# A change to a kernel

A Trainium2 kernel in raw Bass. Each change is traced through the code before it is run; then its result is given, and at the end why.

## The inputs

From the reference program:

~~~python
kernel_name = 'mk_gps_d2_gnn_r16_f355c3'
~~~

The reference program's inputs, by name, type and shape:

~~~text
x: float32 [625, 768]
src: int32 [10000]
dst: int32 [10000]
edge_type_3: int32 [10000]
node_type_3: int32 [625]
L0_gnn_node_emb: float32 [3, 128]
L0_gnn_w_rel1: float32 [3, 896, 896]
L0_gnn_w_root1: float32 [896, 896]
L0_gnn_b1: float32 [896]
L0_gnn_w_rel2: float32 [3, 896, 768]
L0_gnn_w_root2: float32 [896, 768]
L0_gnn_b2: float32 [768]
L0_gnn_w_rel3: float32 [3, 768, 768]
L0_gnn_w_root3: float32 [768, 768]
L0_gnn_b3: float32 [768]
L0_mix_W_qkv: float32 [768, 2304]
L0_mix_b_qkv: float32 [2304]
L0_mix_W_proj: float32 [768, 768]
L0_mix_b_proj: float32 [768]
L0_mix_random_features: float32 [256, 64]
L0_ffn_w_fc: float32 [192, 768]
L0_ffn_b_fc: float32 [192]
L0_ffn_w_proj: float32 [768, 192]
L0_ffn_b_proj: float32 [768]
L0_ffn_alpha_e: float32 [3]
L0_ffn_alpha_r: float32 [3]
L1_gnn_W: float32 [768, 768]
L1_gnn_b: float32 [768]
L1_mix_W_qkv: float32 [768, 2304]
L1_mix_W_proj: float32 [768, 768]
L1_mix_b_proj: float32 [768]
L1_mix_gamma: float32 [768]
L1_mix_beta: float32 [768]
L1_mix_random_features: float32 [256, 64]
L1_ffn_Wg_s: float32 [1, 768, 1536]
L1_ffn_Wu_s: float32 [1, 768, 1536]
L1_ffn_Wd_s: float32 [1, 1536, 768]
L1_ffn_Wg_r: float32 [8, 768, 1536]
L1_ffn_Wu_r: float32 [8, 768, 1536]
L1_ffn_Wd_r: float32 [8, 1536, 768]
L1_ffn_W_router: float32 [768, 8]
L1_ffn_expert_bias: float32 [8]
~~~

## The kernel

This version passes the check below. Parts that the changes do not touch are left out, as marked.

~~~python
from contextlib import ExitStack
import numpy as np
import concourse.bass as bass
from concourse import mybir
F32 = mybir.dt.float32
F32R = mybir.dt.float32r
BF16 = mybir.dt.bfloat16
F16 = mybir.dt.float16
I32 = mybir.dt.int32
U32 = mybir.dt.uint32
ALU = mybir.AluOpType
ACT = mybir.ActivationFunctionType
AX = mybir.AxisListType
P = 128
NODES = 625
TT = (NODES + P - 1) // P
TS = [min(P, NODES - P * t) for t in range(TT)]
ROWS = [(t, 0, P) for t in range(TT - 1)] + [(TT - 1, 0, 112), (TT - 1, 112, TS[TT - 1])]
HN = 314
NT = 2 * HN
D = 768
KD = D // P
# ... lines 23 to 29 left out
HEADS = 12
PAIRS = HEADS // 2
DH = 64
VW = 2 * DH + 2
MF = 256
# ... lines 35 to 39 left out
WE_MIX, WE_GNN, WE_MOE = KD * 256, K1 * 256, KD * 384
RING_SLOTS = 2
# ... lines 42 to 54 left out
class Stream:
    def __init__(self, ring, chunks):
        self.ring, self.chunks, self.base = ring, chunks, len(ring.parts)
        ring.parts += [len(parts) for _, _, parts in chunks]
# ... lines 59 to 62 left out
    def views(self, n):
        kt, cols, _ = self.chunks[n]
        slot = (self.base + n) % RING_SLOTS
        return [b[:, slot, 0:kt * cols].rearrange("p (k c) -> p k c", c=cols) for b in (self.ring.hi, self.ring.lo)]
def load_chunk(sp, st, n):
    g, ring = st.base + n, st.ring
    kt, cols, parts = st.chunks[n]
    if g >= RING_SLOTS:
        sp.wait_ge(ring.lo_done, g - RING_SLOTS + 1)
    dst = ring.raw[:, g % RING_SLOTS, 0:kt * cols].rearrange("p (k c) -> p k c", c=cols)
    for c0, c1, src in parts:
        sp.dma_start(dst[:, :, c0:c1], src).then_inc(ring.loaded[g % RING_SLOTS], 16)
# ... lines 75 to 77 left out
def stream_loads(sp, st, first=RING_SLOTS):
    for n in range(first, len(st.chunks)):
# ... lines 80 to 82 left out
def ring_high(act, st, n):
    if n == len(st.chunks):
        act.wait_ge(*st.freed[n - RING_SLOTS])
        return ring_high(act, st.next, 0)
    if n >= RING_SLOTS:
        act.wait_ge(*st.freed[n - RING_SLOTS])
    g, ring = st.base + n, st.ring
    size = st.chunks[n][0] * st.chunks[n][1]
    act.wait_ge(ring.loaded[g % RING_SLOTS], ring.landed(g))
    act.activation(ring.hi[:, g % RING_SLOTS, 0:size], ring.raw[:, g % RING_SLOTS, 0:size], ACT.Copy).then_inc(ring.hi_done, 1)
def ring_low(dve, st, n):
    if n == len(st.chunks):
        return ring_low(dve, st.next, 0)
    g, ring = st.base + n, st.ring
    size = st.chunks[n][0] * st.chunks[n][1]
    raw, hi, lo = [b[:, g % RING_SLOTS, 0:size] for b in (ring.raw, ring.hi, ring.lo)]
    dve.wait_ge(ring.hi_done, g + 1)
    dve.tensor_tensor(lo, raw, hi.bitcast(F32), ALU.subtract).then_inc(ring.lo_done, 1)
# ... lines 101 to 105 left out
def attend_chunks(w_qkv):
    pw = weight_view(w_qkv)
    chunks = {}
    for c, n in enumerate(V_CHUNK):
        chunks[n] = (KD, 256, [(0, 256, pw[:, :, 2 * D + c * 256:2 * D + (c + 1) * 256])])
    for p, n in enumerate(PAIR_CHUNK):
        chunks[n] = (KD, 256, [(0, P, pw[:, :, p * P:(p + 1) * P]), (P, 2 * P, pw[:, :, D + p * P:D + (p + 1) * P])])
    return [chunks[n] for n in range(len(chunks))]
# ... lines 114 to 117 left out
def rgcn_chunks(w_rel, w_root):
    d_in, d_out = w_root.shape
    sides, chunks = (w_rel[0], w_rel[1], w_rel[2], w_root), []
    for c, w in column_cuts(d_out):
        for group in (sides[0:2], sides[2:4]) if w == P else [(m,) for m in sides]:
            chunks.append((d_in // P, w * len(group),
                           [(w * i, w * (i + 1), weight_view(m)[:, :, c:c + w]) for i, m in enumerate(group)]))
    return chunks
def split_product(pe, out, lhs, rhs, first, last):
    for i, (a, b) in enumerate(((0, 0), (0, 1), (1, 0))):
        mm = pe.matmul(out, lhs[a], rhs[b], start=(first and i == 0), stop=(last and i == 2))
    return mm
def split_product_wide(pe, bank_pair, lhs, rhs, first, last):
    for i, (a, b) in enumerate(((0, 0), (0, 1), (1, 0))):
# ... lines 132 to 166 left out
    link(dve.tensor_tensor(k.rstd[:], k.rstd[:], k.tmp5[:], ALU.mult))
VALUE_LEADS = (0, 1, 2, 7, 3)
LEAD_CHUNKS = 4
def phase_attend(k, name, second, rf=None):
    FUNC = ACT.Exp if second else ACT.Relu
    KV_SCALE = 1.0 / MF if second else 1.0 / (DH * MF)
# ... lines 173 to 179 stand in the diff
        rfin = early[:, 1024:1024 + 2 * DH].rearrange("p (a d) -> p a d", a=2) if second else k.features_in
        qk = k.sb(f"{name}_qk", [P, 2, 2, NT], F32R)
        phik = k.sb(f"{name}_phik", [P, TT, 2, 512], F32R)
        phiq = k.sb(f"{name}_phiq", [P, 4, 2, NT], F32R)
        at_f = feature_major(k.a)
        kv = k.sb(f"{name}_kv", [P, 2, 4, P], F32R)
# ... lines 186 to 191 stand in the diff
            sqf = scratch[:, 2 * NT:4 * NT].rearrange("p (a n) -> p a n", a=2)
            den = scratch[:, 4 * NT:5 * NT]
            sq = k.sb(f"{name}_sq", [P, 2, 2, NT], F32R)
            nh = k.sb(f"{name}_nh", [P, 512], F32R)
            tiny = k.sb(f"{name}_tiny", [P, 1], F32)
            k.x_dram = k.nc.dram_tensor("x_dram", (NODES, D), F32).ap()
        else:
            bv, bq, bp = k.v_bias, k.qk_bias, k.out_bias
# ... lines 200 to 206 stand in the diff
        block = ctx.enter_context(k.nc.Block())
        KEYS, QUERIES = 1, 0
        qk_pair = {KEYS: k.pair[1], QUERIES: k.pair[2]}
        def qk_count(p, a):
            return 2 * p + (1 if a == KEYS else 2)
        def key_bank(t):
            return k.banks[6 + t % 2][0:TS[t], 0:512]
# ... lines 214 to 219 stand in the diff
        def own(hd):
            return slice(hd * DH, (hd + 1) * DH)
        def other(hd):
            return slice((1 - hd) * DH, (2 - hd) * DH)
        def num_pair(hd):
            return k.pair[0] if hd == 0 else k.pair[3 if second else 1]
# ... lines 226 to 232 left out
        def _(pool):
            k.clear_last(pool)
            def square_low(p):
                for a in (KEYS, QUERIES):
                    pool.wait_ge(s["sq_hi"], qk_count(p, a))
                    if p >= 1:
                        if a == KEYS:
                            pool.wait_ge(s["pk_mm"], TT * p)
                        else:
                            pool.wait_ge(s["pq_mm"], 4 * p)
# ... lines 243 to 248 left out
        def _(pe):
            def values(c):
                pe.wait_ge(*st.split(V_CHUNK[c]))
                wh = st.views(V_CHUNK[c])
                for t in range(TT):
                    i = c * TT + t
                    if second and i < TT - 1:
                        continue
# ... lines 257 to 267 left out
            def project_unit(p, u):
                if p == PAIRS:
                    return
                a, j = (KEYS, QUERIES)[u // KD], u % KD
                n = PAIR_CHUNK[p]
                if u == 0:
                    pe.wait_ge(*st.split(n))
                    if p >= 2 and second:
                        pe.wait_ge(s["kv_f"], p - 1)
                    elif p >= 2:
                        pe.wait_ge(s["num_f"], 2 * (p - 2) + 1)
                mm = split_product_wide(pe, qk_pair[a], [w[:, j, a * P:(a + 1) * P] for w in st.views(n)],
                                        lambda b, h: k.xt[:, j, b, h * HN:(h + 1) * HN], j == 0, j == KD - 1)
                if j == KD - 1:
                    mm.then_inc(s["qk_mm"], 1)
            def features_k(p):
                pe.wait_ge(s["qk_lo"], qk_count(p, KEYS))
                for t in range(TT):
# ... lines 286 to 288 left out
                    if t < 2 and p >= 1:
                        pe.wait_ge(s["pq_hi"] if second else s["pq_lo"], 4 * p)
                        if second:
                            pe.wait_ge(s["den_f"], 2 * p - 1)
                            pe.wait_ge(s["num_f"], 2 * p - 1)
# ... lines 294 to 298 left out
                    for hd in range(2):
                        out = key_bank(t)[:, hd * MF:(hd + 1) * MF]
# ... lines 301 to 304 left out
                    project_unit(p + 1, t)
                project_unit(p + 1, TT)
            def features_q(p):
                for m in range(4):
                    i = p * 4 + m
                    if m == 0:
# ... lines 311 to 313 left out
                        elif second:
                            pe.wait_ge(s["den_f"], 2 * p)
                            pe.wait_ge(s["num_f"], 2 * p)
                        else:
                            pe.wait_ge(s["num_f"], 2 * p)
                    if m == 1:
                        pe.wait_ge(s["pk_hi"] if second else s["pk_lo"], TT * (p + 1))
                    if m >= 2:
                        pe.wait_ge(s["pq_hi"] if second else s["pq_lo"], i - 1)
                    pair = query_pair(m)
                    hd, e = divmod(m, 2)
                    for a in range(2):
                        for h in range(2):
                            mm = pe.matmul(pair[:, h, 0:HN], rf2[:, a, e * P:(e + 1) * P],
                                           qk[:, QUERIES, hd, h * HN:(h + 1) * HN],
                                           start=(a == 0), stop=(a == 1 and not second))
                    if second:
                        if m == 0:
                            pe.wait_ge(s["sq_lo"], qk_count(p, QUERIES))
                        for a in range(2):
                            for h in range(2):
                                mm = pe.matmul(pair[:, h, 0:HN], nh[:, m * P:(m + 1) * P],
                                               sq[:, QUERIES, a, h * HN:(h + 1) * HN], start=False, stop=(a == 1))
                    mm.then_inc(s["pq_mm"], 1)
                    if second and m < 3:
                        project_unit(p + 1, KD + m)
# ... lines 340 to 351 stand in the diff
                        for a in range(2):
                            mm = pe.matmul(kv_bank(hd)[:, e, :], phik[0:TS[t], t, a, m * P:(m + 1) * P],
                                           vt[0:TS[t], t, 2 * p + hd, :], start=(t == 0 and a == 0),
# ... lines 355 to 363 stand in the diff
                                                    lambda b, h: phiq[:, m, b, h * HN:(h + 1) * HN],
                                                    m == 2 * hd, m == 2 * hd + 1)
                            continue
                        for b in range(2):
                            for h in range(2):
                                mm = pe.matmul(num_pair(hd)[:, h, 0:HN], kv[:, 0, m, :], phiq[:, m, b, h * HN:(h + 1) * HN],
                                               start=(m == 2 * hd and b == 0), stop=(m == 2 * hd + 1 and b == 1))
                    mm.then_inc(s["at_mm"], 1)
# ... lines 372 to 377 left out
            for a in range(2):
                mm = pe.transpose(k.banks[7][0:DH, a * P:(a + 1) * P], rfin[:, a, :], k.ident[:])
            mm.then_inc(s["rf_turned"], 1)
            for u in range(2 * KD):
                project_unit(0, u)
            values(2)
            pe.wait_ge(s["rf_ready"], 1)
            for p in range(PAIRS):
# ... lines 386 to 393 stand in the diff
            if second:
                act.dma_start(rfin, rf.rearrange("(a p) d -> p a d", p=P)).then_inc(s["rf_in"], 16)
            def v_high(i):
                c, t = divmod(i, TT)
                dst = vt[0:TS[t], t, 4 * c:4 * c + 4, 0:DH]
# ... lines 399 to 404 left out
                act.activation(dst, src.rearrange("p (h d) -> p h d", d=DH), ACT.Copy).then_inc(s["v_hi"], 1)
            def qk_high(p, a, heads=(0, 1)):
                act.wait_ge(s["qk_mm"], qk_count(p, a))
                if p >= 1:
                    if a == KEYS:
                        act.wait_ge(s["pk_mm"], TT * p)
                    else:
                        act.wait_ge(s["pq_mm"], 4 * p)
                for hd in heads:
                    src, dst = qk_pair[a][own(hd), :, 0:HN], halves(qk[own(hd), a, hd, :])
                    if second:
                        ins = act.activation(dst, src, ACT.Copy)
                    else:
                        ins = act.activation(dst, src, ACT.Identity, bias=bq[own(hd), a * PAIRS + p:a * PAIRS + p + 1])
# ... lines 419 to 428 left out
            if not second:
                ring_high(act, st, 1)
            for i in range(2 * TT):
                v_high(i)
                if i % TT == TT - 1:
                    ring_high(act, st, 2 + i // TT)
# ... lines 435 to 438 left out
            if second:
# ... lines 440 to 443 left out
                ring_high(act, st, 4)
            else:
                ring_high(act, st, 4)
                v_high(2 * TT)
                v_high(2 * TT + 1)
            for i in range(2 * TT + 2, 3 * TT):
                v_high(i)
            for p in range(PAIRS):
                for t in range(TT):
# ... lines 453 to 459 stand in the diff
                        elif p >= 1:
                            act.wait_ge(s["pq_lo"], 4 * p)
                        act.activation(pf[0:TS[t], t % 2, 0:512], key_bank(t), FUNC).then_inc(s["pk_f"], 1)
                    act.activation(phik[0:TS[t], t, 0, :], key_bank(t), FUNC).then_inc(s["pk_hi"], 1)
                    if not second and p >= 1 and t in (1, 2):
# ... lines 465 to 467 left out
                for m in range(4):
                    i = p * 4 + m
                    src = query_pair(m)[:, :, 0:HN]
                    act.wait_ge(s["pq_mm"], i + 1)
                    if p >= 1 and m == 0:
                        act.wait_ge(s["at_mm"], 2 * p)
                    if second:
                        if m >= 2:
                            act.wait_ge(s["pq_lo"], i - 1)
                        else:
                            act.wait_ge(s["pk_lo"], TT * (p + 1))
                        act.activation(halves(pf[:, m % 2, :]), src, FUNC).then_inc(s["pq_f"], 1)
                    act.activation(halves(phiq[:, m, 0, :]), src, FUNC).then_inc(s["pq_hi"], 1)
                    if m == 0 and p + 1 < PAIRS and not second:
# ... lines 482 to 503 stand in the diff
                    if p >= 1:
                        act.wait_ge(s["at_out"], p)
                    for n, hd in enumerate((1, 0)):
                        act.wait_ge(s["at_mm"], 2 * p + n + 1)
                        act.activation(halves(den[own(hd), :]), num_pair(hd)[other(hd), :, 0:HN], ACT.Identity,
                                       bias=tiny[other(hd), 0:1]).then_inc(s["den_f"], 1)
                    if p + 1 < PAIRS:
                        squares(p + 1, QUERIES)
                else:
                    for n, hd in enumerate((1, 0)):
                        act.wait_ge(s["at_mm"], 2 * p + n + 1)
                        act.activation(halves(at_f[own(hd), p, :]), num_pair(hd)[other(hd), :, 0:HN], ACT.Copy)\
                            .then_inc(s["at_out"], 1)
# ... lines 517 to 536 stand in the diff
                dve.tensor_tensor(dst, src.rearrange("p (h d) -> p h d", d=DH), hi, ALU.subtract).then_inc(s["v_lo"], 1)
            def values(c):
                for i in range(c * TT, (c + 1) * TT):
                    t = i - c * TT
                    if not second:
                        dve.wait_ge(s["v_mm"], i + 1)
# ... lines 543 to 552 left out
            def qk_low(p, a, heads=(0, 1)):
                for hd in heads:
                    dve.wait_ge(s["qk_hi"], 2 * qk_count(p, a) - 1 + hd)
                    src, hi = qk_pair[a][own(hd), :, 0:HN], halves(qk[own(hd), a, hd, :].bitcast(F32))
                    lo = halves(qk[other(hd), a, hd, :])
                    if second:
                        ins = dve.tensor_tensor(lo, src, hi, ALU.subtract)
                    else:
                        ins = dve.scalar_tensor_tensor(lo, src, bq[own(hd), a * PAIRS + p:a * PAIRS + p + 1], hi,
# ... lines 562 to 564 left out
            def normalise(p):
                dve.wait_ge(s["num_f"], 2 * p + 2)
                dve.tensor_tensor(at_f[:, p, :], at_f[:, p, :], den, ALU.mult).then_inc(s["at_out"], 1)
            if not second:
                ring_low(dve, st, 1)
            values(0)
            ring_low(dve, st, 2)
            values(1)
            ring_low(dve, st, 3)
            dve.wait_ge(s["rf_turned"], 1)
            for hd in range(2):
                ins = dve.tensor_copy(rff[own(hd), :], k.banks[7][0:DH, 0:MF])
# ... lines 577 to 582 left out
            if second:
                v_low(2 * TT)
                v_low(2 * TT + 1)
                ring_low(dve, st, 4)
                for i in range(2 * TT + 2, 3 * TT):
                    v_low(i)
            else:
                ring_low(dve, st, 4)
                values(2)
            for p in range(PAIRS):
                for t in range(TT):
                    dve.wait_ge(s["pk_hi"], p * TT + t + 1)
                    hi = phik[0:TS[t], t, 0, :].bitcast(F32)
                    if second:
                        ins = dve.tensor_tensor(phik[0:TS[t], t, 1, :], pf[0:TS[t], t % 2, 0:512], hi, ALU.subtract)
                    else:
                        ins = dve.scalar_tensor_tensor(phik[0:TS[t], t, 1, :], key_bank(t), 0.0, hi, ALU.max, ALU.subtract)
                    ins.then_inc(s["pk_lo"], 1)
                    if second and p >= 1 and t < 4:
                        quarter = den[:, t * (NT // 4):(t + 1) * (NT // 4)]
                        if t == 0:
                            dve.wait_ge(s["den_f"], 2 * p)
# ... lines 605 to 613 left out
                for m in range(4):
                    dve.wait_ge(s["pq_hi"], p * 4 + m + 1)
                    hi = phiq[:, m, 0, :].bitcast(F32)
                    if second:
                        ins = dve.tensor_tensor(phiq[:, m, 1, :], pf[:, m % 2, :], hi, ALU.subtract)
                    else:
                        ins = dve.scalar_tensor_tensor(halves(phiq[:, m, 1, :]), query_pair(m)[:, :, 0:HN], 0.0, halves(hi),
                                                       ALU.max, ALU.subtract)
# ... lines 622 to 652 stand in the diff
                    at_part = halves(at_f[own(hd), p, :])
                    dve.wait_ge(s["at_out"], 2 * p + n + 1)
                    dve.tensor_tensor(at_part, num_pair(hd)[own(hd), :, 0:HN], at_part, ALU.add).then_inc(s["num_f"], 1)
                if second:
                    for n, hd in enumerate((1, 0)):
                        dve.wait_ge(s["at_mm"], 2 * p + n + 1)
                        dve.tensor_copy(halves(at_f[own(hd), p, :]), num_pair(hd)[own(hd), :, 0:HN]).then_inc(s["num_f"], 1)
# ... lines 660 to 667 left out
def phase_project(k, name, src, dst, edge_type, node_emb, node_type):
    flat = k.psum[:].rearrange("p b n -> p (b n)")
    with ExitStack() as ctx:
        k.begin(ctx)
        st = k.streams[name]
# ... lines 673 to 685 left out
        own = k.sb("own_type", [P, 1], F32)
        spare = k.a[:].rearrange("p t d -> p (t d)")
        cuts = np.cumsum([0, RELS * ET, 2 * (STEPS + 1), ET, STEPS + 1, STEPS, SW, NT, NT]).tolist()
        part = [slice(a, b) for a, b in zip(cuts, cuts[1:])]
# ... lines 690 to 711 left out
        def _(sp):
# ... lines 713 to 724 left out
            for i, e in enumerate((src, dst, edge_type)):
# ... lines 726 to 731 left out
        def _(pool):
            k.clear_last(pool)
            pool.iota(own[:], [[0, 1]], base=0, channel_multiplier=1,
# ... lines 735 to 738 left out
        def _(pe):
            def check():
                pe.wait_ge(s["ones_r"], 1)
                pe.wait_ge(s["decoded"], TT)
                for r in range(RELS):
                    for u in range(TT):
                        for h in range(2):
                            pe.matmul(k.pair[0][:, h, 0:HN], k.ones[:], k.C[:, r, u, h * HN:(h + 1) * HN],
# ... lines 747 to 773 left out
            for c in range(3):
                pe.wait_ge(*st.split(c))
                wh = st.views(c)
                for t in range(TT):
                    i = c * TT + t
                    if i < PROJ_BANKS:
                        continue
# ... lines 781 to 795 left out
            for t in range(TT):
                for h in range(2):
                    mm = pe.matmul(k.pair[2][:, h, 0:HN], k.ones[:], k.C[:, 0, t, h * HN:(h + 1) * HN],
                                   start=(t == 0), stop=(t == TT - 1))
        @block.scalar
        def _(act):
            for t in range(KD):
                act.activation(at[:, t, 0, :], at_f[:, t, :], ACT.Copy).then_inc(s["t_hi"], 1)
            ring_high(act, st, 1)
# ... lines 805 to 808 left out
            for t in range(TT):
# ... lines 810 to 812 left out
                act.activation(quot[:, t % 2, :], raw[:, t % 2, :], ACT.Identity, bias=shift[:, 0:1],
                               scale=1.0 / BASE).then_inc(s["quot"], 1)
# ... lines 815 to 817 left out
                act.activation(quot2[:, t % 2, :], upper[:, t % 2, :], ACT.Identity, bias=shift[:, 0:1],
                               scale=1.0 / BASE).then_inc(s["quot2"], 1)
                if t == 2:
                    ring_high(act, st, 2)
# ... lines 822 to 825 left out
            ring_high(act, st, 3)
        @block.vector
        def _(dve):
# ... lines 829 to 857 left out
            def type_rows():
                dve.wait_ge(s["own_made"], 1)
                for g in range(1, 4):
                    rows = slice(32 * g, 32 * (g + 1))
                    ins = dve.tensor_scalar(own[rows, :], own[rows, :], -32.0 * g, None, ALU.add)
# ... lines 863 to 865 left out
                dve.tensor_scalar(k.kind_rows[:, 0:NODES], type_f, own[:, 0:1], None, ALU.is_equal)
# ... lines 867 to 884 left out
            def steps_to_take():
# ... lines 886 to 888 left out
                link(dve.tensor_reduce(b, k.pair[0][:, :, 0:HN], AX.XY, ALU.add))
# ... lines 890 to 900 left out
            def count_again():
                steps_to_take()
                dve.memset(checks[:, 1:2], 0.0).then_inc(s["added"], TT + 1)
                hot_rows(slice(0, 1))
# ... lines 905 to 924 left out
            ring_low(dve, st, 1)
            for step in range(EARLY):
                decode(step)
            for i in range(3 * TT):
# ... lines 929 to 938 left out
                if i in (TT, 2 * TT):
                    ring_low(dve, st, 1 + i // TT)
# ... lines 941 to 948 left out
BASE = 256
# ... lines 950 to 986 left out
def phase_start(k, src, dst, edge_type, b_qkv, b_proj, rf):
    flat = k.psum[:].rearrange("p b n -> p (b n)")
    with ExitStack() as ctx:
# ... lines 990 to 1015 left out
        def _(sp):
            for i, e in enumerate((src, dst, edge_type)):
# ... lines 1018 to 1031 left out
        def _(pool):
# ... lines 1033 to 1039 left out
            pool.memset(k.ident[:], 0.0).then_inc(s["consts"], 1)
            pool.wait_ge(s["consts"], 1)
            pool.affine_select(out=k.ident[:], in_=k.ident[:], compare_op=ALU.not_equal, fill=1.0, base=0,
                               pattern=[[-1, P]], channel_multiplier=1).then_inc(s["consts"], 1)
        @block.vector
        def _(dve):
# ... lines 1046 to 1051 left out
            def strips(g):
                at = slice(g * GROUP, (g + 1) * GROUP)
# ... lines 1054 to 1056 left out
            def low(i):
                t, j0, j1 = X_TURNS[i]
                dve.wait_ge(s["hi_done"], i + 1)
                at = slice(t * P, t * P + TS[t])
# ... lines 1061 to 1095 left out
            ring_low(dve, k.streams["m0"], 0)
# ... lines 1097 to 1107 left out
        def _(act):
            def hot(n):
# ... lines 1110 to 1114 left out
                act.activation(src_hot[:, n % UNROLL, :], away[:, i % 2, :], ACT.Relu, bias=weight[:, 0, n:n + 1],
                               scale=minus[:, 1, n:n + 1]).then_inc(s["act_hot"], 1)
# ... lines 1117 to 1125 left out
            ring_high(act, k.streams["m0"], 0)
# ... lines 1127 to 1139 left out
        def _(pe):
            def turn(i):
# ... lines 1142 to 1147 left out
                for j in range(j0, j1):
                    mm = pe.transpose(k.banks[7][:, (j - j0) * P:(j - j0) * P + TS[t]], xn[0:TS[t], t, j * P:(j + 1) * P],
                                      k.ident[0:TS[t], 0:TS[t]])
# ... lines 1151 to 1156 left out
            for i in range(3):
                mm = pe.transpose(edges_t[:, i, :], edges_r[:, i, :], k.ident[0:ET, 0:ET])
# ... lines 1159 to 1177 left out
def rgcn_plan(d_out):
    cuts, jobs, chunk_of, y_of, y_jobs = column_cuts(d_out), [], {}, {}, []
    chunks = 0
    for c, (_, w) in enumerate(cuts):
        groups = [(0, 1), (2, 3)] if w == P else [(0,), (1,), (2,), (3,)]
        for group in groups:
            for i, r in enumerate(group):
                chunk_of[c, r] = (chunks, i * w)
            rels = [r for r in group if r < RELS]
            if rels:
                for i, r in enumerate(rels):
                    y_of[c, r] = (len(y_jobs), i * w)
                y_jobs.append((c, rels))
            chunks += 1
# ... lines 1192 to 1203 left out
def phase_rgcn(k, name, h_in, h_out, d_in, d_out, bias, layer, led=0):
# ... lines 1205 to 1208 left out
    with ExitStack() as ctx:
        k.begin(ctx)
        st = k.streams[name]
# ... lines 1212 to 1235 left out
        for job in jobs:
            n = chunk_of[job[1], job[2]][0]
            if job[0] != "G" and n not in seen:
                seen.add(n)
                if layer == 0 and n + 1 < len(st.chunks):
                    begins[job] = n + 1
        ends = {chunk_of[c, r][0]: (kind, c, r) for kind, c, r in jobs if kind != "G"}
        splits = {job: n + RING_SLOTS for n, job in ends.items() if n + RING_SLOTS <= len(st.chunks)}
# ... lines 1244 to 1265 left out
        def _(pe):
            def sum_counts(r):
                if r == 2:
                    pe.wait_ge(s["sum_read"], 2)
                for t in range(TT):
                    for h in range(2):
                        mm = pe.matmul(k.pair[2 + r % 2][:, h, 0:HN], k.ones[:], k.C[:, r, t, h * HN:(h + 1) * HN],
                                       start=(t == 0), stop=(t == TT - 1))
                mm.then_inc(s["sum_mm"], 1)
            def embed_products(n):
                w = st.chunks[n][1]
# ... lines 1277 to 1279 left out
                for a, v in enumerate(st.views(n)):
# ... lines 1281 to 1285 left out
            for job in jobs:
                kind, c, r = job
                n, off = chunk_of[c, r]
                if kind == "Y":
# ... lines 1290 to 1309 left out
                    continue
                for m in range(cuts[c][1] // P):
                    i = g_at[c, r] + m
                    pair = k.pair[2 + i % 2]
# ... lines 1314 to 1317 left out
                    if kind == "G":
                        v, col = y_of[c, r]
                        pe.wait_ge(s["y_lo"], TT * (v + 1))
                        for t in range(TT):
                            for a in range(2):
                                for h in range(2):
                                    mm = pe.matmul(pair[:, h, 0:HN], y[0:TS[t], v % 2, t, a, col + m * P:col + (m + 1) * P],
                                                   k.C[0:TS[t], r, t, h * HN:(h + 1) * HN],
                                                   start=(t == 0 and a == 0), stop=(t == TT - 1 and a == 1))
                    else:
                        pe.wait_ge(*st.split(n))
                        cols = slice(off + m * P, off + (m + 1) * P)
                        wh = [v[:, :, cols] for v in st.views(n)]
                        for j in range(full):
                            mm = split_product_wide(pe, pair, [v[:, j, :] for v in wh],
                                                    lambda b_, h: h_in(j)[:, b_, h * HN:(h + 1) * HN], j == 0, j == kt - 1)
                        if layer == 0:
                            pe.wait_ge(s["ew_lo"], n + 1)
                            for h in range(2):
                                mm = pe.matmul(pair[:, h, 0:HN], ew[0:TYPE_ROWS, n % 2, cols],
# ... lines 1338 to 1345 left out
        def _(act):
            def embed_high(n):
                w = st.chunks[n][1]
# ... lines 1349 to 1382 left out
        def _(dve):
# ... lines 1384 to 1404 left out
            for job in jobs:
# ... lines 1406 to 1422 left out
                ms = cuts[c][1] // P
# ... lines 1424 to 1456 left out
        mm = pe.transpose(banks[j // 4][:, (j % 4) * P:(j % 4) * P + TS[t]], src[0:TS[t], j * P:(j + 1) * P],
                          k.ident[0:TS[t], 0:TS[t]])
    return mm
def turned_high(act, k, t, banks):
    for bank, (j0, j1) in zip(banks, ((0, 4), (4, KD))):
        src = bank[:, 0:(j1 - j0) * P].rearrange("p (j n) -> p j n", n=P)[:, :, 0:TS[t]]
        ins = act.activation(k.xt[:, j0:j1, 0, t * P:t * P + TS[t]], src, ACT.Copy)
    return ins
def turned_low(dve, k, t, banks):
    for bank, (j0, j1) in zip(banks, ((0, 4), (4, KD))):
        src = bank[:, 0:(j1 - j0) * P].rearrange("p (j n) -> p j n", n=P)[:, :, 0:TS[t]]
        at = slice(t * P, t * P + TS[t])
        ins = dve.tensor_tensor(k.xt[:, j0:j1, 1, at], src, k.xt[:, j0:j1, 0, at].bitcast(F32), ALU.subtract)
# ... lines 1470 to 1491 left out
def phase_last_layer_ffn(k, name, h_in, bias, w_fc, b_fc, w_proj, b_proj, alpha_e, alpha_r, led):
# ... lines 1493 to 1496 left out
    with ExitStack() as ctx:
        k.begin(ctx)
        st = k.streams[name]
# ... lines 1500 to 1525 left out
        bp = early[:, 0, :]
# ... lines 1527 to 1573 left out
        def _(sp):
# ... lines 1575 to 1581 left out
            sp.dma_start(bp[HP:HP + 1, :], b_proj.rearrange("(o d) -> o d", o=1)).then_inc(s["ffn_in"], 16)
# ... lines 1583 to 1736 left out
        def _(act):
# ... lines 1738 to 1748 left out
            def normal(n):
                t0, t1 = PARTS[n]
                act.wait_ge(s["shift_made"], n + 1)
                for t in range(t0, t1):
# ... lines 1753 to 1755 left out
                    act.activation(xn(t)[0:ts, :], k.x[0:ts, t, :], ACT.Identity, bias=k.shift[0:ts, t:t + 1],
                                   scale=k.rstd[0:ts, t:t + 1]).then_inc(s["xn_ready"], 1)
# ... lines 1758 to 1766 left out
            def tanh(u):
                c0, c1, g = UNITS_H[u]
                act.wait_ge(s["g_in"], u + 1)
                act.activation(th[u], sq[u], ACT.Tanh, scale=GELU_C).then_inc(s["g_tanh"], 1)
# ... lines 1771 to 1778 left out
            def normal2(n):
                t0, t1 = PARTS[n]
                act.wait_ge(s["shift2_made"], n + 1)
                for t in range(t0, t1):
                    ts = TS[t]
                    act.activation(k.a[0:ts, t, :], k.x[0:ts, t, :], ACT.Identity, bias=k.shift[0:ts, t:t + 1],
                                   scale=k.rstd[0:ts, t:t + 1]).then_inc(s["xn2_ready"], 1)
# ... lines 1786 to 1792 left out
            for n, (kind, c, r) in enumerate(body):
# ... lines 1794 to 1807 left out
                if n == PREP_AT + PREPS:
                    act.activation(w1[HP:HP + 1, 0, 0, :], bp[HP:HP + 1, :], ACT.Copy).then_inc(s["row_hi"], 1)
# ... lines 1810 to 1829 left out
            act.wait_ge(*st.freed[len(st.chunks) - 1])
# ... lines 1831 to 1841 left out
        def _(dve):
# ... lines 1843 to 1912 left out
            def scale(n):
# ... lines 1914 to 2041 left out
        second = lambda j: hb[:, j, :, :]
# ... lines 2043 to 2047 left out
def phase_mix_out(k, name, b_proj, gamma, beta, x_src, bias, router, shared):
    UNITS = 3 * TT
    BANKS = 6
    with ExitStack() as ctx:
        k.begin(ctx)
        st = k.streams[name]
# ... lines 2054 to 2061 left out
        bp, gm, bt, bg = [rows[:, i, :] for i in range(4)]
# ... lines 2063 to 2146 left out
        def _(act):
# ... lines 2148 to 2155 left out
            def normal(n):
                t0, t1 = PARTS[n]
                act.wait_ge(s["shift3_made"], n + 1)
                for t in range(t0, t1):
                    ts = TS[t]
                    act.activation(y_sb[0:ts, t, :], k.x[0:ts, t, :], ACT.Identity, bias=k.shift[0:ts, t:t + 1],
                                   scale=k.rstd[0:ts, t:t + 1]).then_inc(s["xn3_ready"], 1)
# ... lines 2163 to 2165 left out
            def again(t):
# ... lines 2167 to 2169 left out
                act.activation(y_sb[0:TS[t], t, :], k.x[0:TS[t], t, :], ACT.Identity, bias=shift[0:TS[t], t:t + 1],
                               scale=k.rstd[0:TS[t], t:t + 1]).then_inc(s["xn_made"], 1)
# ... lines 2172 to 2176 left out
            for i in range(UNITS):
                c, t = divmod(i, TT)
                act.wait_ge(s["u_mm"], i + 1)
                act.activation(y[0:TS[t], t, 0, c * 256:(c + 1) * 256], unit_bank(i)[0:TS[t], 0:256], ACT.Copy,
                               scale=dinv[0:TS[t], t:t + 1]).then_inc(s["y_hi"], 1)
# ... lines 2182 to 2204 left out
        def _(dve):
# ... lines 2206 to 2246 left out
            def scale(n):
# ... lines 2248 to 2321 left out
GC = 384
# ... lines 2323 to 2334 left out
def load_shared(sp, k, src, i):
    dst = shared_raw(k, i).rearrange("p (k c) -> p k c", c=GC)
    sp.dma_start(dst, src[i]).then_inc(k.moe_loaded[i % RAW], 16)
# ... lines 2338 to 2372 left out
        before = k.sb(f"{name}_before", [P, 2, EXPERTS + 1], F32)
# ... lines 2374 to 2765 left out
CH_ELEMS = KD // 2 * CH_COLS
# ... lines 2767 to 2773 left out
RAWS = 6
# ... lines 2775 to 2789 left out
def load_preset(sp, k, weights, i):
    src = routed_chunk(weights, i)
    at = i % RAWS
    dst = k.moe_raw[:, at * CH_ELEMS:(at + 1) * CH_ELEMS].rearrange("p (k c) -> p k c", k=src.shape[1])
    sp.dma_start(dst, src).then_inc(k.moe_loaded[LOADED_BY[at]], 16)
# ... lines 2795 to 2797 left out
def phase_routed_experts(k, name, routed, shared):
    with ExitStack() as ctx:
# ... lines 2800 to 2854 left out
        def _(sp):
            def load(weights, i):
                src = routed_chunk(weights, i)
                dst = raw[i % RAWS].rearrange("p (k c) -> p k c", k=src.shape[1])
                sp.dma_start(dst, src).then_inc(loaded[i % RAWS], 16)
# ... lines 2860 to 2879 left out
            for i, r in enumerate((1, 2, 4)):
                wait_low(sp, last, NC - RAWS + r)
                take_wait(sp)
                dst = k.moe_raw[:, i * WE_MOE:(i + 1) * WE_MOE].rearrange("p (k c) -> p k c", c=GC)
                sp.dma_start(dst, src[i]).then_inc(k.last_loaded[i], 16)
# ... lines 2885 to 2930 left out
        def _(act):
# ... lines 2932 to 2948 left out
            def job_out(j):
                act.wait_ge(s["now_made"], j + 2)
                act.wait_ge(s["y_mm"], j + 1)
                act.activation(y[:, 0:DC], y_bank(0)[:, 0:DC], ACT.Copy, scale=w_now[:, 0:1]).then_inc(s["y_act"], 1)
                wait_used(act, j, NC - 1)
                act.activation(y[:, DC:D], y_bank(1)[:, 0:DC], ACT.Copy, scale=w_now[:, 0:1]).then_inc(s["y_act"], 1)
# ... lines 2955 to 3293 left out
        after, between = RING * CH_ELEMS + SPL * WE_MOE, SPL * WE_MOE
# ... lines 3295 to 3473 left out
    def sb(self, name, shape, dt):
        return self.inner.enter_context(self.nc.sbuf_tensor(name, shape, dt))
# ... lines 3476 to 3489 left out
        psum = ctx.enter_context(nc.psum_tensor("psum", [P, 8, 512], F32))
        k.psum = psum
        k.banks = [psum[:, b, :] for b in range(8)]
        k.pair = [psum[:, 2 * b:2 * b + 2, :] for b in range(4)]
# ... lines 3494 to 3496 left out
        k.ident = k.sb("ident", [P, P], F32)
# ... lines 3498 to 3524 left out
        for st, after in zip(in_order, in_order[1:]):
# ... lines 3526 to 3561 left out
~~~

## The check

Each version is built for the chip and then run in the instruction-level simulator with its race detector on. The run must end, and the outputs must be finite and agree with the reference within bounds. A version can fail by a data race, a semaphore race, a deadlock, NaN or inf, wrong values, a read of memory that it has not written, or a refusal by the build. The simulator fills memory that was never written with NaN and refuses most reads of bytes that still belong to an earlier tile.

## Change 1, to the kernel above

~~~diff
--- before.py
+++ after.py
@@ -173,7 +173,8 @@
     with ExitStack() as ctx:
         k.begin(ctx)
         st = k.streams[name]
-        vt = k.sb(f"{name}_v", [P, TT, HEADS, VW], F32R)
+        vw, lo_at = (VW, DH + 2) if second else (P, DH)
+        vt = k.sb(f"{name}_v", [P, TT, HEADS, vw], F32R)
         early = k.a[:].rearrange("p t d -> p (t d)")
         vf = early[:, 0:512].rearrange("p (a n) -> p a n", a=2)
         rff = early[:, 512:512 + MF]
@@ -186,6 +187,7 @@
         kvf = k.sb(f"{name}_kvf", [P, 4, P], F32)
         kvt = k.sb(f"{name}_kvt", [P, 4, DH], F32)
         rf2 = k.sb(f"{name}_rf2", [P, 2, MF], F32R)
+        by_value = None if second else k.sb(f"{name}_by_value", [P, 2, MF], F32)
         if second:
             scratch = k.x[:].rearrange("p t d -> p (t d)")
             pf = scratch[:, 0:2 * NT].rearrange("p (a n) -> p a n", a=2)
@@ -200,7 +202,7 @@
         s = signals(k, name, (
             "saved", "rf_in", "chain", "ones_set", "rf_turned", "rf_bd", "rf_hi", "rf_ready", "v_mm", "v_f", "v_hi",
             "v_lo", "qk_mm", "qk_hi", "qk_lo", "sq_hi", "sq_lo", "pk_mm", "pk_f", "pk_hi", "pk_lo",
-            "pq_mm", "pq_f", "pq_hi", "pq_lo", "kv_mm", "kv_part", "kv_f", "kv_hi", "kv_lo", "at_mm", "den_f", "num_f",
+            "pq_mm", "pq_f", "pq_hi", "pq_lo", "by_mm", "by_act", "by_dve", "kv_mm", "kv_part", "kv_f", "kv_hi", "kv_lo", "at_mm", "den_f", "num_f",
             "at_out"))
         st.freed.update({n: (s["v_mm"], TT * (c + 1)) for c, n in enumerate(V_CHUNK)})
         st.freed.update({n: (s["qk_mm"], 2 * (p + 1)) for p, n in enumerate(PAIR_CHUNK)})
@@ -214,6 +216,8 @@
         def query_pair(m):
             return k.pair[0] if m % 2 == 0 else k.pair[3]
         def kv_bank(hd):
+            if not second:
+                return k.pair[1][:, hd, MF:2 * MF].rearrange("p (e v) -> p e v", v=P)
             return k.pair[1][:, hd, 0:2 * VW].rearrange("p (e v) -> p e v", v=VW)
         def value_bank(i):
             return k.banks[VALUE_LEADS[i] if second and i < TT else i % 2]
@@ -340,12 +344,30 @@
                     elif m == 1:
                         for u in range(KD, KD + 3):
                             project_unit(p + 1, u)
+            def by_values(p):
+                for hd in (1, 0):
+                    for t in range(TT):
+                        for a in range(2):
+                            mm = pe.matmul(k.pair[1][:, hd, 0:MF], vt[0:TS[t], t, 2 * p + hd, :],
+                                           phik[0:TS[t], t, a, hd * MF:(hd + 1) * MF], start=(t == 0 and a == 0),
+                                           stop=(t == TT - 1 and a == 1))
+                    mm.then_inc(s["by_mm"], 1)
+            def turn_values(p, hd):
+                if hd == 1:
+                    pe.wait_ge(s["by_act"], p + 1)
+                else:
+                    pe.wait_ge(s["by_dve"], p + 1)
+                for e in range(2):
+                    mm = pe.transpose(kv_bank(hd)[:, e, :], by_value[:, hd, e * P:(e + 1) * P], k.ident[:])
+                mm.then_inc(s["kv_mm"], 1)
             def keys_values(p):
                 pe.wait_ge(s["pk_lo"], TT * (p + 1))
                 if p + 1 < PAIRS:
                     pe.wait_ge(s["sq_hi"] if second else s["qk_lo"], qk_count(p + 1, KEYS))
                 elif p >= 1:
                     pe.wait_ge(s["kv_f"] if second else s["num_f"], p if second else 2 * p - 1)
+                if not second:
+                    return by_values(p)
                 for m in range(4):
                     hd, e = divmod(m, 2)
                     for t in range(TT):
@@ -355,9 +377,11 @@
                                            stop=(t == TT - 1 and a == 1))
                 mm.then_inc(s["kv_mm"], 1)
             def attend(p):
-                pe.wait_ge(s["kv_lo"], p + 1)
+                pe.wait_ge(s["kv_lo"], p + 1 if second else 2 * p + 1)
                 pe.wait_ge(s["pq_lo"], 4 * (p + 1))
-                for hd in (1, 0):
+                for n, hd in enumerate((1, 0)):
+                    if not second:
+                        pe.wait_ge(s["kv_lo"], 2 * p + n + 1)
                     for m in (2 * hd, 2 * hd + 1):
                         if second:
                             mm = split_product_wide(pe, num_pair(hd), [kv[:, a, m, :] for a in range(2)],
@@ -386,8 +410,15 @@
                 features_k(p)
                 features_q(p)
                 keys_values(p)
-                for u in range(KD + 3, 2 * KD):
-                    project_unit(p + 1, u)
+                if second:
+                    for u in range(KD + 3, 2 * KD):
+                        project_unit(p + 1, u)
+                else:
+                    turn_values(p, 1)
+                    project_unit(p + 1, KD + 3)
+                    turn_values(p, 0)
+                    project_unit(p + 1, KD + 4)
+                    project_unit(p + 1, KD + 5)
                 attend(p)
         @block.scalar
         def _(act):
@@ -453,7 +484,7 @@
                     i = p * TT + t
                     act.wait_ge(s["pk_mm"], i + 1)
                     if p >= 1 and t == 0:
-                        act.wait_ge(s["kv_mm"], p)
+                        act.wait_ge(s["kv_mm"], p if second else 2 * p)
                     if second:
                         if t >= 2:
                             act.wait_ge(s["pk_lo"], i - 1)
@@ -482,22 +513,35 @@
                         qk_high(p + 1, KEYS, (1,))
                     if m == 0 and p + 1 < PAIRS and second:
                         squares(p + 1, KEYS)
-                if p + 5 <= len(st.chunks):
+                    if m == 0 and not second and p + 5 <= len(st.chunks):
+                        ring_high(act, st, p + 5)
+                if second and p + 5 <= len(st.chunks):
                     ring_high(act, st, p + 5)
-                act.wait_ge(s["kv_mm"], p + 1)
-                if p >= 1:
-                    act.wait_ge(s["kv_f"], p)
-                for hd in range(2):
-                    ins = act.activation(kvt[:, 2 * hd:2 * hd + 2, :], kv_bank(hd)[:, :, DH + 2:VW], ACT.Copy, scale=KV_SCALE)
-                ins.then_inc(s["kv_part"], 1)
-                act.wait_ge(s["kv_f"], p + 1)
                 if second:
-                    ins = act.activation(kv[:, 0, :, :], kvf[:], ACT.Copy)
+                    act.wait_ge(s["kv_mm"], p + 1)
+                    if p >= 1:
+                        act.wait_ge(s["kv_f"], p)
+                    for hd in range(2):
+                        ins = act.activation(kvt[:, 2 * hd:2 * hd + 2, :], kv_bank(hd)[:, :, DH + 2:VW], ACT.Copy,
+                                             scale=KV_SCALE)
+                    ins.then_inc(s["kv_part"], 1)
+                    act.wait_ge(s["kv_f"], p + 1)
+                    act.activation(kv[:, 0, :, :], kvf[:], ACT.Copy).then_inc(s["kv_hi"], 1)
                 else:
-                    for hd in range(2):
+                    act.wait_ge(s["by_mm"], 2 * p + 1)
+                    act.activation(by_value[:, 1, :], k.pair[1][:, 1, 0:MF], ACT.Copy).then_inc(s["by_act"], 1)
+                    for n, hd in enumerate((1, 0)):
                         ms = slice(2 * hd, 2 * hd + 2)
-                        ins = act.activation(kv[:, 0, ms, own(hd)], kvf[:, ms, own(hd)], ACT.Copy)
-                ins.then_inc(s["kv_hi"], 1)
+                        act.wait_ge(s["kv_mm"], 2 * p + n + 1)
+                        if p >= 1:
+                            act.wait_ge(s["kv_f"], 2 * p)
+                        act.activation(kvt[:, ms, :], kv_bank(hd)[:, :, DH:P], ACT.Copy, scale=KV_SCALE).then_inc(s["kv_part"], 1)
+                        if n == 1:
+                            continue
+                        act.wait_ge(s["kv_f"], 2 * p + 1)
+                        act.activation(kv[:, 0, ms, own(hd)], kvf[:, ms, own(hd)], ACT.Copy).then_inc(s["kv_hi"], 1)
+                    act.wait_ge(s["kv_f"], 2 * p + 2)
+                    act.activation(kv[:, 0, 0:2, own(0)], kvf[:, 0:2, own(0)], ACT.Copy).then_inc(s["kv_hi"], 1)
                 if p + 1 < PAIRS and second:
                     qk_high(p + 1, QUERIES)
                 if second:
@@ -517,20 +561,18 @@
         @block.vector
         def _(dve):
             link = Link(dve, s["chain"])
-            dve.memset(vt[:, :, :, DH + 1:DH + 2].bitcast(F32), 0.0)
-            dve.memset(kvf[:], 0.0)
             if second:
+                dve.memset(vt[:, :, :, DH + 1:DH + 2].bitcast(F32), 0.0)
+                dve.memset(kvf[:], 0.0)
                 dve.memset(tiny[:], 1e-6)
                 dve.memset(nh[:].bitcast(F32), 0.0)
-            ins = dve.memset(vt[:, :, :, DH:DH + 1].bitcast(F32), 1.0)
-            if second:
-                link(ins)
+                link(dve.memset(vt[:, :, :, DH:DH + 1].bitcast(F32), 1.0))
                 for hd in range(2):
                     ins = dve.memset(nh[own(hd), hd * MF:(hd + 1) * MF].bitcast(F32), -0.5)
-            link(ins)
+                link(ins)
             def v_low(i):
                 c, t = divmod(i, TT)
-                dst = vt[0:TS[t], t, 4 * c:4 * c + 4, DH + 2:VW]
+                dst = vt[0:TS[t], t, 4 * c:4 * c + 4, lo_at:vw]
                 hi = vt[0:TS[t], t, 4 * c:4 * c + 4, 0:DH].bitcast(F32)
                 src = value_bank(i)[0:TS[t], 0:256] if second else vf[0:TS[t], i % 2, :]
                 dve.wait_ge(s["v_hi"], i + 1)
@@ -622,31 +664,40 @@
                     ins.then_inc(s["pq_lo"], 1)
                     if m == 0 and p + 1 < PAIRS and not second:
                         qk_low(p + 1, KEYS, (1,))
-                if p + 5 <= len(st.chunks):
+                    if m == 1 and not second and p + 5 <= len(st.chunks):
+                        ring_low(dve, st, p + 5)
+                if second and p + 5 <= len(st.chunks):
                     ring_low(dve, st, p + 5)
-                if not second and p < TT:
-                    dve.tensor_tensor(k.x[0:TS[p], p, :], k.x[0:TS[p], p, :], bp[0:TS[p], :], ALU.add)
-                dve.wait_ge(s["kv_part"], p + 1)
-                if p >= 1:
-                    dve.wait_ge(s["kv_lo"], p)
-                    dve.wait_ge(s["kv_hi"], p)
-                for hd in range(2):
-                    ms = slice(2 * hd, 2 * hd + 2)
-                    ins = dve.scalar_tensor_tensor(kvf[:, ms, own(hd)], kv_bank(hd)[:, :, 0:DH], KV_SCALE, kvt[:, ms, :],
-                                                   ALU.mult, ALU.add)
-                    if second:
+                if second:
+                    dve.wait_ge(s["kv_part"], p + 1)
+                    if p >= 1:
+                        dve.wait_ge(s["kv_lo"], p)
+                        dve.wait_ge(s["kv_hi"], p)
+                    for hd in range(2):
+                        ms = slice(2 * hd, 2 * hd + 2)
+                        dve.scalar_tensor_tensor(kvf[:, ms, own(hd)], kv_bank(hd)[:, :, 0:DH], KV_SCALE, kvt[:, ms, :],
+                                                 ALU.mult, ALU.add)
                         ins = dve.tensor_scalar(kvf[:, ms, other(hd)], kv_bank(hd)[:, :, DH:DH + 1].broadcast_to([P, 2, DH]),
                                                 KV_SCALE, None, ALU.mult)
-                ins.then_inc(s["kv_f"], 1)
-                dve.wait_ge(s["kv_hi"], p + 1)
-                if second:
-                    ins = dve.tensor_tensor(kv[:, 1, :, :], kvf[:], kv[:, 0, :, :].bitcast(F32), ALU.subtract)
+                    ins.then_inc(s["kv_f"], 1)
+                    dve.wait_ge(s["kv_hi"], p + 1)
+                    dve.tensor_tensor(kv[:, 1, :, :], kvf[:], kv[:, 0, :, :].bitcast(F32), ALU.subtract).then_inc(s["kv_lo"], 1)
                 else:
-                    for hd in range(2):
+                    dve.wait_ge(s["by_mm"], 2 * p + 2)
+                    dve.tensor_copy(by_value[:, 0, :], k.pair[1][:, 0, 0:MF]).then_inc(s["by_dve"], 1)
+                    for n, hd in enumerate((1, 0)):
                         ms = slice(2 * hd, 2 * hd + 2)
-                        ins = dve.tensor_tensor(kv[:, 0, ms, other(hd)], kvf[:, ms, own(hd)],
-                                                kv[:, 0, ms, own(hd)].bitcast(F32), ALU.subtract)
-                ins.then_inc(s["kv_lo"], 1)
+                        dve.wait_ge(s["kv_part"], 2 * p + n + 1)
+                        if p >= 1:
+                            dve.wait_ge(s["kv_lo"], 2 * p)
+                            dve.wait_ge(s["kv_hi"], 2 * p)
+                        dve.scalar_tensor_tensor(kvf[:, ms, own(hd)], kv_bank(hd)[:, :, 0:DH], KV_SCALE, kvt[:, ms, :],
+                                                 ALU.mult, ALU.add).then_inc(s["kv_f"], 1)
+                        dve.wait_ge(s["kv_hi"], 2 * p + n + 1)
+                        dve.tensor_tensor(kv[:, 0, ms, other(hd)], kvf[:, ms, own(hd)],
+                                          kv[:, 0, ms, own(hd)].bitcast(F32), ALU.subtract).then_inc(s["kv_lo"], 1)
+                    if p < TT:
+                        dve.tensor_tensor(k.x[0:TS[p], p, :], k.x[0:TS[p], p, :], bp[0:TS[p], :], ALU.add)
                 if p + 1 < PAIRS and second:
                     qk_low(p + 1, QUERIES)
                 for n, hd in enumerate((1, 0) if not second else ()):
~~~

### Trace

1. Hunks in order, for `second` false unless noted.
- `vt` width becomes P=128 (hi 0:64, lo 64:128). `second` keeps 130.
- New SBUF `by_value` [P,2,256] F32.
- New semaphores `by_mm`, `by_act`, `by_dve`.
- `kv_bank(hd)` moves to `k.pair[1][:, hd, 256:512]`, that is bank 2+hd, upper half.
- PE: `by_values`, `turn_values`; `keys_values` returns early. `attend` waits `kv_lo` per head. The outer loop interleaves the turns with `project_unit`.
- ACT: `kv_mm` at t==0 becomes 2p; `ring_high` moves to m==0; the kv section is split per head.
- DVE: memsets of `vt` and `kvf` only for `second`; `v_low` target uses `lo_at:vw`; `ring_low` moves to m==1; per-head kv section; the `k.x` bias add moves to after it.

2. Shapes and legality. `by_values` uses `vt[0:TS[t], t, 2p+hd, :]` as the stationary operand, 128 columns, and `phik[..., hd*256:(hd+1)*256]` as moving. The output is [128,256] in cols 0:256 of bank 2+hd. Rows 0:64 are the hi part and rows 64:128 the lo part. Each `transpose` turns a [128,128] F32 block of `by_value` with `k.ident` (F32) into cols 256+128e. After it, cols 0:DH are hi and DH:P are lo, features on partitions. ACT scales the lo part into `kvt` and DVE adds the scaled hi part. The arithmetic matches the old result.

3. Removed memsets. Does anything read `vt` col 64 as ones, or `kvf` outside `own`? With width 128, `v_high` fills 0:64 and `v_low` fills 64:128, so all columns are written for rows 0:TS[t], the only rows read. `kvf` is written at `[:, ms, own(hd)]` and read at the same place. This closes. `by_value` halves are each written before their turn: half 1 by ACT (`by_act`), half 0 by DVE (`by_dve`).

4. Counts. `by_mm` gains 2 per p: hd 1 gives 2p+1, hd 0 gives 2p+2. `kv_mm`, `kv_part`, `kv_f`, `kv_hi` and `kv_lo` each gain 2 per p. At p=0 the order is: `by_mm` 1, ACT copy, `by_act` 1, turn 1, `kv_mm` 1, `kv_part` 1, `kv_f` 1, `kv_hi` 1, `kv_lo` 1. Head 0 follows with 2 throughout. At p=3 the values are 7 and 8; at p=5 they are 11 and 12. The ACT wait at t==0, `kv_mm` 2p, fits. The `second` counts stay one per p.

5. Deadlock through the moved ring work? ACT's `ring_high(p+5)` waits `freed[p+3]`. With nine chunks and pair 0 projected before `values(2)`, the chunk table itself is left out. If pair p is chunk p+3 for p≥1, the wait is `qk_mm` 2(p+1), met before `features_q(p)`. DVE's `ring_low` at m==1 waits on the ACT copy issued after m==0's `pq_hi`, which precedes m==1's on ACT. No cycle shows. PE waiting on `by_act` needs ACT through its m loop, whose `pq_mm` values are already issued. `by_dve` needs `by_mm` 2p+2, issued before any turn.

6. Reuse of `by_value`. ACT writes half 1 at p+1 after having waited `kv_mm` 2p+1, the turn that read it. DVE writes half 0 at p+1 after `kv_part` 2p+2, which followed `kv_mm` 2p+2. Closed. `kvt` halves: ACT waits `kv_f` 2p before overwriting. `kv`: ACT's write at p follows `kv_mm` 2p+1, issued by PE after `attend(p-1)`; the Trainium skill (TensorE: Matmul & The Clock Gate) states that matmuls complete in program order. Closed.

7. Banks before the sum. `by_values` overwrites pair[1], which held keys of p+1. The guard is `qk_lo` at `qk_count(p+1, KEYS)`; at p=5 it is `num_f` 2p-1=9, the release of `num_pair(1)` of p=4. This closes. During the turns: ACT copies bank 3 while PE fills bank 2. The turn into bank 3 follows `by_act`, the turn into bank 2 follows `by_dve`. ACT's read of bank 2 and DVE's read of bank 3 are in different banks. Within a bank, ACT then DVE is ordered by `kv_part`. Closed.

8. Banks at `attend`. Head 1 goes first, and `num_pair(1)` is `k.pair[3 if second else 1]`, so `k.pair[1]`. Its matmuls write `num_pair(hd)[:, h, 0:HN]` for h=0,1: banks 2 and 3, cols 0:314. `kv_bank(0)` is bank 2, cols 256:512. The overlap is bank 2, cols 256:314, which is e=0, v 0:58, inside the hi part that DVE reads as `kv_bank(hd)[:, :, 0:DH]`. Question: are both readers of `kv_bank(0)` finished?

9. The PE waits before that first matmul are `pe.wait_ge(s["kv_lo"], p + 1 if second else 2 * p + 1)`, `pq_lo` 4(p+1), and again `kv_lo` 2p+n+1 with n=0, that is 2p+1. At p=0 PE needs `kv_lo` ≥ 1. On DVE that increment belongs to head 1's `kv[:, 0, ms, other(hd)]` subtract. Only after it does DVE wait `kv_part` 2 and run the `scalar_tensor_tensor` reading `kv_bank(0)`. ACT's read of `kv_bank(0)` follows `kv_hi` 1 and `kv_mm` 2, and nothing ties its completion to `kv_lo` 1. The waits for 2p+2 come only at n=1, after head 1's matmuls have been issued.

10. Could another PE wait cover it? Between `turn_values(p, 0)` and `attend(p)` stand `project_unit(p+1, KD+4)` and `KD+5`; `project_unit` waits only at u==0. At p=5 these return at once, leaving nothing but the `kv_lo` 11 and `pq_lo` 24 waits. `by_dve` covers only the copy from cols 0:256. The old code waited for a `kv_lo` attached after both heads, so its shared bank was safe. The new order leaves DVE's read and PE's write of bank 2 unordered in every p. For the ACT read the bytes are v 64:128, cols 320 and up for e=0, so no shared bytes, but it is the same bank and quadrants. The Trainium skill (PSUM — Partial Sum Buffer) calls a TensorE write beside a ScalarE or VectorE read of one bank and quadrant a collision, whatever the address.

11. Remaining places. The `k.x` bias add touches SBUF unrelated to the kv chain and stays in DVE order. `num_f` and `at_out` counts are unchanged. `by_value` adds 2048 bytes per partition and `vt` gives back 480; the total cannot be formed.

12. Weighing. No stuck wait, unwritten read or illegal operand shows. Step 9's missing order is present in all six pairs and independent of left-out lines, since the whole of `attend` up to the matmul is printed. Wrong values could follow if the write lands before the read, but the unordered access is met first by the race detector. The forecast is a data race on PSUM bank 2 between head 1's sum and the reads of head 0's turned product.

Verdict before the run: it fails with a data race (chance of passing: 6 in 100).

### Result

The version failed with a data race.

~~~text
PsumBankConflict: PSUM bank conflict (core 0): PE WRITE(psum) and the earlier Activation READ(psum) both use PSUM bank 2, partitions 0-31, and nothing orders them: the earlier instruction is Activation instruction #94 and engine PE is only synchronized with Activation instructions through #93.
Prior Instruction I-2473 : ACT Activation wait:S[m0_kv_mm]>=2 out=[dt.float32@m0_kvt_set:[[256, 128], [1, 128]]] in=[dt.float32@psum_set+1344:[[4096, 128], [128, 2], [1, 64]], 0, 0.00006103515625, 0] func=ActivationFunctionType.Copy  update:S[m0_kv_part]++1
Current Instruction I-1590 :  PE Matmult wait:S[m0_kv_lo]>=1 out=[dt.float32@psum_set+1024:[[4096, 128], [1, 314]]] in=[dt.float32r@m0_phiq_set+2512:[[5024, 128], [1, 314]], dt.float32r@m0_kv_set+256:[[1024, 128], [1, 128]]] start_tensor_calc=True stop_tensor_calc=False tile_size=(128, 128) tile_position=(0, 0) 
~~~

## Trying a fix

Steps 8 to 10 found it: at p=0 `m0_kv_lo`>=1 releases PE's write of bank 2 (psum_set+1024), while Activation #94 reads `kv_bank(0)` there. A repair can order both engines' head 0 reads before head 1's first matmul; `kv_f` 2p+2 does that without waiting for head 0's split.

~~~diff
--- before.py
+++ after.py
@@ -378,5 +378,5 @@
                 mm.then_inc(s["kv_mm"], 1)
             def attend(p):
-                pe.wait_ge(s["kv_lo"], p + 1 if second else 2 * p + 1)
+                pe.wait_ge(s["kv_lo"] if second else s["kv_f"], p + 1 if second else 2 * p + 2)
                 pe.wait_ge(s["pq_lo"], 4 * (p + 1))
                 for n, hd in enumerate((1, 0)):
~~~

DVE raises `kv_f` to 2p+2 on its own read of `kv_bank(0)`, issued after `kv_part` 2p+2, so ACT's read is ordered too. The loop still waits `kv_lo` 2p+1 and 2p+2. No cycle arises: head 0's turn is issued before `attend`, and the next `kv_f` increment follows the next pair's products. No space is added. The remaining risk is a later fault that this stop hid, in the moved ring work or left-out lines. Chance of passing: 86 in 100.

The patched version passed the check.

The run confirms, in the simulator and not on a chip, that `kv_f` at `2 * p + 2` closes the conflict and that the moved ring work ends without a deadlock. The patch cures the fault, since `kv_f` at `2 * p + 2` follows both reads of `kv_bank(0)`, and the loop keeps its per-head `kv_lo` waits for its operands. It gives up one overlap: head 1's sum can no longer start before head 0's turned product is read. Head 0's subtract may still run beside it. No hunk was tested alone.

## Why change 1 failed

The Trainium skill (PSUM — Partial Sum Buffer) asks that PSUM be guarded by bank and 32-partition quadrant, not by address, so a wait before a PSUM write has to cover each pending read, by another engine, of the bank in the quadrants that the write touches. Before the change the single `kv_lo` increment of a pair came after both heads' reads, and `attend(p)` waited for it before either sum.

On a chip an overlapping pair raises `PSUM_COLLISION` by the same page, and readers mostly get wrong data. DVE's unordered read of columns 256:320 also shares columns 256:314 with the write, so it could read head 1's sum (not run).

The trace in hindsight. The forecast was right, by the true cause. Steps 8 to 10 decided it, and step 10 names the ACT read that the message reports: 1344 - 1024 = 320, column 320 of bank 2, past the write's last column 313. Step 4's "with 2 throughout" is wrong for `by_dve`, which gains one per pair and stands at 1 after pair 0; nothing turns on it, since `turn_values` waits for `p + 1`. Step 5 rested on the left-out chunk table; the patched version, with the same ring moves, settles that no deadlock arises in the simulator. The DVE read that steps 9 and 10 also name is not in the message; the patched version orders it through the same `kv_f` wait.

To carry over. When one wait that covered several PSUM reads is split, check the first write that the earlier count releases against every read by another engine that is still pending, by bank and 32-partition quadrant rather than by bytes.
